# A change to a kernel

A Trainium2 kernel in raw Bass. Each change is traced through the code before it is run; then its result is given, and at the end why.

## The inputs

From the reference program:

~~~python
kernel_name = 'mk_gnn_preln_d1_gnn_r8_d2d58e'
_drawn_inputs = setup_inputs
def setup_inputs(seed: int=0):
    np.random.seed(seed)
    _w = jnp.asarray
    def _rec_inputs():
        import jax
        import jax.numpy as jnp
        _gk = jax.random.key(seed)
        x = -0.000202 + 1 * jax.random.normal(jax.random.fold_in(_gk, 1), (12500, 128), jnp.float32)
        src = jax.random.randint(jax.random.fold_in(_gk, 2), (200000,), 0, 12500, jnp.int32)
        dst = jax.random.randint(jax.random.fold_in(_gk, 3), (200000,), 0, 12500, jnp.int32)
        _o = jnp.argsort(dst, stable=True)
        src = src[_o]
        dst = dst[_o]
        edge_attr_128 = 0.000133148 + 1.00009 * jax.random.normal(jax.random.fold_in(_gk, 12), (200000, 128), jnp.float32)
        return (x, src, dst, edge_attr_128)
    x, src, dst, edge_attr_128 = _rec_inputs()
    def _L0_gnn_setup():
        import jax, jax.numpy as jnp
        import numpy as np
        N_NODES = 6250
        N_EDGES = 100000
        H = 128
        LN_EPS = 1e-05
        def _layernorm(h, gamma, beta):
            mu = jnp.mean(h, axis=-1, keepdims=True)
            var = jnp.mean(jnp.square(h - mu), axis=-1, keepdims=True)
            return gamma * (h - mu) * jax.lax.rsqrt(var + LN_EPS) + beta
        key = jax.random.key(seed)
        ks = jax.random.split(key, 8)
        x = jax.random.normal(ks[0], (N_NODES, H), dtype=jnp.float32)
        senders = jax.random.randint(ks[1], (N_EDGES,), 0, N_NODES, dtype=jnp.int32)
        receivers = jax.random.randint(ks[2], (N_EDGES,), 0, N_NODES, dtype=jnp.int32)
        edge_feat = jax.random.normal(ks[3], (N_EDGES, H), dtype=jnp.float32)
        lim = 1.0 / np.sqrt(3 * H)
        W1 = jax.random.uniform(ks[4], (3 * H, H), minval=-lim, maxval=lim, dtype=jnp.float32)
        b1 = jax.random.uniform(ks[5], (H,), minval=-lim, maxval=lim, dtype=jnp.float32)
        ln_gamma = jnp.ones((H,), dtype=jnp.float32)
        ln_beta = jnp.zeros((H,), dtype=jnp.float32)
        return {'x': x, 'senders': senders, 'receivers': receivers, 'edge_feat': edge_feat, 'W1': W1, 'b1': b1, 'ln_gamma': ln_gamma, 'ln_beta': ln_beta}
    _L0_gnn_all = _L0_gnn_setup()
    _L0_gnn_in = {k: v for k, v in _L0_gnn_all.items() if k in ('W1', 'b1', 'ln_gamma', 'ln_beta')}
    del _L0_gnn_all
    return {'x': x, 'src': src, 'dst': dst, 'edge_attr_128': edge_attr_128, 'L0_gnn_W1': _L0_gnn_in['W1'], 'L0_gnn_b1': _L0_gnn_in['b1'], 'L0_gnn_ln_gamma': _L0_gnn_in['ln_gamma'], 'L0_gnn_ln_beta': _L0_gnn_in['ln_beta']}
def setup_inputs(seed=0):
    import zlib
    import numpy as np
    out = dict(_drawn_inputs(seed))
    spreads = {'L0_gnn_ln_gamma': (1.0, 0.2), 'L0_gnn_ln_beta': (0.0, 0.1)}
    factors = {}
    for name, (base, spread) in spreads.items():
        noise = np.random.default_rng([zlib.crc32(name.encode()), seed]).standard_normal(out[name].shape)
        drawn = base * np.exp(spread * noise) if base else spread * noise
        out[name] = jnp.asarray(drawn.astype(out[name].dtype))
    for name, factor in factors.items():
        out[name] = (out[name] * factor).astype(out[name].dtype)
    return out
~~~

## The kernel

This version passes the check below. Parts that the changes do not touch are left out, as marked.

~~~python
from contextlib import ExitStack
import concourse.bass as bass
from concourse import mybir
F32 = mybir.dt.float32
I32 = mybir.dt.int32
ALU = mybir.AluOpType
ACT = mybir.ActivationFunctionType
AX = mybir.AxisListType
P = 128
H = 128
EPS = 1e-5
SUB = 4
GROUP = P * SUB
UNROLL = 4
WIN = 64
# ... lines 16 to 18 left out
AHEAD = 5
WIDE = 512
CHUNK = 7
SHARED = 3
def past(value, n):
    return not isinstance(value, int) or value >= n
def build(nc, x, src, dst, edge_attr, w1, b1, gamma, beta, out):
    N, E = x.shape[0], edge_attr.shape[0]
    BLOCKS = -(-N // P)
    LAST_ROWS = N - (BLOCKS - 1) * P
    FULL_GROUPS = E // GROUP
    GROUPS = -(-E // GROUP)
    ROUNDS = -(-GROUPS // UNROLL)
    TAIL_START = E - GROUP
    TAIL_DONE = (FULL_GROUPS * GROUP - TAIL_START) // SUB
    QUADS = 4
    ROWS = -(-GROUPS // QUADS)
    ID_ROWS = QUADS * ROWS
    PER_GROUP = P // UNROLL
    CHUNKS = BLOCKS // CHUNK
    ALL_BLOCKS = ROUNDS - 1 + AHEAD
# ... lines 40 to 43 left out
    EARLY_AT = AHEAD + 3
    LEFT = GROUPS - (ROUNDS - 1) * UNROLL
    assert BLOCKS == ROUNDS and CHUNKS % 2 == 0 and CHUNKS * CHUNK == BLOCKS and CHUNKS >= 6
# ... lines 47 to 49 left out
    assert LEFT == 3 and WIDES * WIDE <= ALL_BLOCKS * P and AHEAD <= CHUNK
    assert PER_GROUP * (UNROLL - 1) + LEAD + WIN <= 3 * P
# ... lines 52 to 55 left out
    with ctx:
        def sb(name, shape, dt=F32):
            return ctx.enter_context(nc.sbuf_tensor(name, shape, dt))
        def bank(name):
            return ctx.enter_context(nc.psum_tensor(name, [P, 512], F32))
        def sem(name):
            return ctx.enter_context(nc.semaphore(name))
        x_all = sb("x_all", [P, ALL_BLOCKS, H])
        aggr = sb("aggr", [P, ALL_BLOCKS * P])
        src_f = sb("src_f", [P, ID_ROWS, SUB])
        dst_f = sb("dst_f", [P, ID_ROWS, SUB])
        base_all = sb("base_all", [P, ID_ROWS])
        base_i = sb("base_i", [1, ID_ROWS], I32)
        scale_all = sb("scale_all", [P, ALL_BLOCKS])
# ... lines 70 to 76 stand in the diff
        w_b = sb("w_b", [P, H])
        w_c = sb("w_c", [P, H])
        b1_all = sb("b1_all", [P, H])
# ... lines 80 to 88 stand in the diff
        pair_sum = sb("pair_sum", [P, CHUNK, 2])
        pair_gap = sb("pair_gap", [P, CHUNK])
        gap_sq = sb("gap_sq", [P, CHUNK])
        four_var = sb("four_var", [P, CHUNK])
        deviation = sb("deviation", [P, CHUNK])
        ids_at = ALL_BLOCKS * P - 2 * QUADS * GROUP
        ids_f = aggr[:, ids_at:].rearrange("p (a q e) -> p a q e", a=2, q=QUADS)
        ids_i = aggr[:, ids_at:].bitcast(I32).rearrange("p (a q e) -> p a q e", a=2, q=QUADS)
# ... lines 97 to 101 left out
        edges = sb("edges", [P, UNROLL, GROUP])
        a_rows = sb("a_rows", [P, UNROLL, SUB, H])
        b_win = sb("b_win", [P, UNROLL, H])
        picks = sb("picks", [P, UNROLL, SUB], I32)
        onehot = sb("onehot", [P, 4, SUB, P])
        edge_cols = sb("edge_cols", [P, 2, GROUP])
        onehot_cols = sb("onehot_cols", [P, 2, GROUP])
# ... lines 109 to 112 left out
        early_picks = sb("early_picks", [P, EARLY_GROUPS, SUB], I32)
# ... lines 114 to 131 left out
        ps_hot = [bank("ps_hot0"), bank("ps_hot1")]
        ps_pre = [bank("ps_pre0"), bank("ps_pre1")]
        ps_sum = bank("ps_sum")
        ps_fin = bank("ps_fin")
        ps_sums = [ps_sum[:, 0:WIN], ps_fin[:, P:P + WIN]]
        ps_total = [ps_fin[:, 0:P], ps_edge[0][:, 0:P]]
        ps_hb, ps_b = ps_fin[:, 2 * P:3 * P], ps_fin[:, 3 * P:4 * P]
# ... lines 139 to 144 stand in the diff
        s_w_a = sem("s_w_a")
        s_weights = sem("s_weights")
        s_ids = [sem("s_ids_src"), sem("s_ids_dst")]
        s_x = [sem("s_x0"), sem("s_x1")]
        s_pad = sem("s_pad")
        s_const = sem("s_const")
# ... lines 151 to 166 left out
        s_h_cols = sem("s_h_cols")
        s_tab = sem("s_tab")
        s_a_kept = [sem("s_a_kept_dve"), sem("s_a_kept_act")]
        s_a_stored = [sem("s_a_stored0"), sem("s_a_stored1")]
# ... lines 171 to 177 stand in the diff
        s_b_win = [sem(f"s_b_win{u}") for u in range(UNROLL)]
        s_a_rows = [[sem(f"s_a_rows{u}_{k}") for k in range(SUB)] for u in range(UNROLL)]
        s_picks = sem("s_picks")
# ... lines 181 to 187 stand in the diff
        s_z = sem("s_z")
        s_msg = sem("s_msg")
        s_sum = sem("s_sum")
        s_added = sem("s_added")
# ... lines 192 to 235 left out
        def first_block(c):
            return 0 if isinstance(c, int) and c == CHUNKS - 1 else c * CHUNK + CHUNK
        def node_rows(tensor, c):
            return tensor[bass.ds(first_block(c) * P, CHUNK * P), :].rearrange("(b p) f -> p b f", p=P)
        def a_tile(c, par):
            return centred[:, 0, :, :] if isinstance(c, int) and c == CHUNKS - 1 else a_out[:, par, :, :]
        def group_rows(start):
            return edge_attr[bass.ds(start, GROUP), :].rearrange("(p k) f -> p (k f)", p=P)
        def start_of(i, u):
            if isinstance(i, int) and i * UNROLL + u >= FULL_GROUPS:
                return TAIL_START
            return i * (UNROLL * GROUP) + u * GROUP
        def x_block(b):
            return x_all[:, bass.ds(b, 1), :].rearrange("p o f -> p (o f)")
        def before(i, u):
            return (i, u - 1) if u else (i - 1, UNROLL - 1)
        def after(i, u, n):
            return (i, u + n) if u + n < UNROLL else (i + 1, u + n - UNROLL)
        @block.sync
        def _(sp):
            def load_x(c, par):
                if not isinstance(c, int) or c != CHUNKS - 2:
                    sp.dma_start(x_all[:, bass.ds(first_block(c), CHUNK), :], node_rows(x, c)).then_inc(s_x[par], 16)
# ... lines 259 to 266 left out
            def load_ids(a, ids):
                full = FULL_GROUPS - (QUADS - 1) * ROWS
                sp.dma_start(ids_i[0:ROWS, a, 0:QUADS - 1, :],
                             ids[0:(QUADS - 1) * ROWS * GROUP].rearrange("(q r e) -> r q e", q=QUADS - 1, r=ROWS)
                             ).then_inc(s_ids[a], 16)
                sp.dma_start(ids_i[0:full, a, QUADS - 1, :],
                             ids[(QUADS - 1) * ROWS * GROUP:FULL_GROUPS * GROUP].rearrange("(r e) -> r e", r=full)
# ... lines 274 to 280 left out
            def store_a(pair, par):
                c = pair * 2 + par
                sp.wait_ge(s_a_kept[1], c + 1)
                if isinstance(c, int) and c >= CHUNKS - SHARED:
                    sp.wait_ge(s_a_kept[0], c - CHUNKS + SHARED + 1)
                sp.dma_start(node_rows(table_a, c), a_tile(c, par)).then_inc(s_a_stored[par], 16)
            load_x(0, 0)
            sp.dma_start(early_picks[:, :, :],
                         src[0:EARLY_GROUPS * EARLY * UNROLL * GROUP].rearrange(
# ... lines 290 to 293 left out
            load_ids(1, dst)
# ... lines 295 to 298 left out
            for tile, row in ((b1_all, b1), (gamma_all, gamma), (beta_all, beta)):
                sp.dma_start(tile[:, :], row.rearrange("(o f) -> o f", o=1).to_broadcast([P, H])
# ... lines 301 to 305 left out
            with sp.Fori(0, CHUNKS // 2 - 1 - X_LEAD) as pair:
# ... lines 307 to 309 left out
            for par in range(2):
                store_a(CHUNKS // 2 - 1 - X_LEAD, par)
                next_x(CHUNKS // 2 - 1, par)
            with sp.Fori(CHUNKS // 2 - X_LEAD, CHUNKS // 2 - 2) as pair:
                for par in range(2):
                    store_a(pair, par)
            for c in range(CHUNKS - 4, CHUNKS):
                store_a(c // 2, c % 2)
            sp.wait_ge(s_planned, 2)
            crooked = sp.value_load(flag[0:1, 0:1], min_val=0, max_val=ID_ROWS)
            with sp.If(crooked < 1):
                def step(i, u):
# ... lines 322 to 335 stand in the diff
                def round_(i):
                    for u in range(UNROLL):
                        step(i, u)
                    sp.wait_ge(s_out, i - 2)
                    sp.dma_start(out[bass.ds((i - 3) * P, P), :], out_rows[:, 0, :]).then_inc(s_out_stored, 16)
                def load_early(s):
# ... lines 342 to 344 left out
                    sp.dma_start(a_rows[:, UNROLL - 1, :, :],
                                 table_early[bass.ds(s * (SUB * P), SUB * P), :].rearrange("(k p) f -> p k f", p=P)
# ... lines 347 to 364 left out
            with sp.Else():
# ... lines 366 to 370 left out
                with sp.Fori(1, FULL_GROUPS) as g:
                    load(g, g * GROUP)
                load(FULL_GROUPS, TAIL_START)
                with sp.Fori(0, BLOCKS - 1) as b:
                    sp.wait_ge(s_out, b + 1)
                    sp.dma_start(out[bass.ds(b * P, P), :], out_rows[:, 0, :]).then_inc(s_out_stored, 16)
                sp.wait_ge(s_out, BLOCKS)
                sp.dma_start(out[(BLOCKS - 1) * P:N, :], out_rows[0:LAST_ROWS, 0, :]).then_inc(s_out_stored, 16)
                sp.wait_ge(s_out_stored, BLOCKS * 16)
        @block.gpsimd
        def _(pool):
            pool.memset(ident[:, :], 0.0).then_inc(s_const, 1)
# ... lines 383 to 390 stand in the diff
            pool.iota(count[:, :], pattern=[[1, WIDE]], base=0, channel_multiplier=0,
                      allow_small_or_imprecise_dtypes=True).then_inc(s_pad, 1)
            def gather_early(s):
                for k in range(SUB):
                    at = (EARLY_AT + s * SUB + k) * P
                    pool.indirect_dma_start(
                        aggr[:, at:at + P], None, x[:, :],
                        bass.IndirectOffsetOnAxis(ap=early_picks[:, s, k:k + 1], axis=0),
# ... lines 399 to 409 left out
            pool.tensor_tensor(diagonal[0:ROWS, :, 0:ROWS],
                               ident[0:ROWS, 0:ROWS].unsqueeze(1).to_broadcast([ROWS, QUADS, ROWS]),
                               lowest[0:ROWS, :].unsqueeze(2).to_broadcast([ROWS, QUADS, ROWS]), ALU.mult
# ... lines 413 to 415 left out
            pool.tensor_tensor(b_first[:, :, :], b_first[:, :, :],
                               b1_all[:, :].unsqueeze(1).to_broadcast([P, AHEAD, H]), ALU.add
# ... lines 418 to 420 left out
            for par in range(2):
                pool.wait_ge(s_a_stored[par], (CHUNKS // 2) * 16)
            with pool.If(crooked < 1):
                def step(i, u):
# ... lines 425 to 428 left out
                    for k in range(SUB):
                        pool.indirect_dma_start(
                            a_rows[:, u, k, :], None, table_a[:, :],
                            bass.IndirectOffsetOnAxis(ap=picks[:, u, k:k + 1], axis=0),
# ... lines 433 to 448 left out
            with pool.Else():
                pool.wait_ge(s_b_stored, ROUNDS * 16)
                with pool.Fori(0, GROUPS) as g:
                    pool.wait_ge(g_picks, (g + 1) * 2)
                    pool.sem_inc(s_gate_pool, 1)
                    for k in range(SUB):
                        pool.indirect_dma_start(
                            a_rows[:, 0, k, :], None, table_a[:, :],
                            bass.IndirectOffsetOnAxis(ap=picks[:, 0, k:k + 1], axis=0),
                        ).then_inc(g_rows[k], 16)
                        pool.indirect_dma_start(
                            a_rows[:, 1, k, :], None, table_b[:, :],
                            bass.IndirectOffsetOnAxis(ap=picks[:, 1, k:k + 1], axis=0),
                        ).then_inc(g_rows[SUB + k], 16)
# ... lines 463 to 469 stand in the diff
                                      ids_f[0:ROWS, a, q, k::SUB], ident[0:ROWS, 0:ROWS])
                mm.then_inc(s_ids_turned, 1)
            def turn_chunk(c, par):
                pe.wait_ge(s_centred, c + 1)
                if past(c, 2):
                    pe.wait_ge(s_h_cols, c - 1)
                for k in range(CHUNK):
                    mm = pe.transpose(ps_turn[par][k // 4][:, (k % 4) * P:(k % 4 + 1) * P],
                                      centred[:, par, k, :], ident[:, :])
                mm.then_inc(s_turned, 1)
            def table_chunk(c, par):
# ... lines 481 to 483 left out
                if isinstance(c, int) and c - 2 >= CHUNKS - SHARED:
                    pe.wait_ge(s_a_kept[0], c - 1 - CHUNKS + SHARED)
                for k in range(CHUNK):
                    mm = pe.matmul(ps_tab[par][k // 4][:, (k % 4) * H:(k % 4 + 1) * H],
                                   h_cols[:, par, k, :], w_a[:, :], start=True, stop=True)
                mm.then_inc(s_tab, 1)
# ... lines 490 to 495 left out
            with pe.Fori(2, CHUNKS // 2 - 1) as pair:
# ... lines 497 to 499 left out
            for c in range(CHUNKS - 2, CHUNKS):
                turn_chunk(c, c % 2)
                table_chunk(c - 1, (c - 1) % 2)
            table_chunk(CHUNKS - 1, 1)
            for k in range(AHEAD):
                mm = pe.matmul(ps_first[k // 4][:, (k % 4) * H:(k % 4 + 1) * H],
                               h_cols[:, 1, k, :], w_b[:, :], start=True, stop=True)
            mm.then_inc(s_b_first, 1)
            pe.wait_ge(s_cast[0], 1)
            for a in range(2):
                pe.wait_ge(s_a_kept[a], (SHARED, CHUNKS)[a] - 1)
# ... lines 511 to 516 left out
            for q in range(QUADS):
                mm = pe.matmul(ps_bad, bad[0:ROWS, q:q + 1], ones[0:ROWS, 0:1],
                               start=(q == 0), stop=(q == QUADS - 1))
            mm.then_inc(s_plan, 1)
            pe.wait_ge(s_cast[0], 3)
            turn_ids(0, 1)
            for a in range(2):
                pe.wait_ge(s_a_kept[a], (SHARED, CHUNKS)[a])
# ... lines 525 to 536 left out
            def turn_total(b, place=0):
# ... lines 538 to 540 left out
                pe.transpose(ps_total[place], staged[:, place, :], ident[:, :]).then_inc(s_fin_turned, 1)
            def turn_hb(j):
# ... lines 543 to 545 left out
                pe.transpose(ps_hb, hb_rows[:, :], ident[:, :]).then_inc(s_hb_turned, 1)
# ... lines 547 to 549 left out
            with pe.If(crooked < 1):
                def turn(i, u):
                    g = i * UNROLL + u
                    pe.wait_ge(s_edges[u], (i + 1) * 16)
                    if past(g, 2):
                        pe.wait_ge(s_edge_cols, g - 1)
                    for k in range(SUB):
# ... lines 557 to 568 stand in the diff
                    pe.wait_ge(s_hot_cols, g + 1)
                    pe.wait_ge(s_b_win[u], (i + 1) * 16)
                    if past(g, 2):
                        pe.wait_ge(s_z, g - 1)
# ... lines 573 to 583 stand in the diff
                    for k in range(SUB):
                        mm = pe.matmul(ps_sums[u % 2], msg[:, u % 2, k, :], onehot[:, u, k, 0:WIN],
                                       start=(k == 0), stop=(k == SUB - 1))
                    mm.then_inc(s_sum, 1)
                def turn_early(r):
                    pe.wait_ge(s_e_norm, r + 1)
                    pe.wait_ge(s_added, r * UNROLL + 1)
                    pe.transpose(ps_early, e_norm[:, :], ident[:, :]).then_inc(s_e_turned, 1)
# ... lines 592 to 595 left out
                def round_(i, groups=UNROLL, early=False, early_before=False):
                    last = groups < UNROLL
                    for u in range(groups):
                        if not (last and u == groups - 1):
                            turn(*after(i, u, 1))
# ... lines 601 to 605 left out
                        if u == 2:
# ... lines 607 to 610 left out
                            if not last:
# ... lines 612 to 635 left out
            with pe.Else():
# ... lines 637 to 641 left out
                with pe.Fori(0, GROUPS) as g:
                    pe.wait_ge(g_edges, (g + 1) * 16)
                    for k in range(SUB):
                        mm = pe.transpose(ps_edge[0][:, k * P:(k + 1) * P],
                                          edges[:, 0, k * H:(k + 1) * H], ident[:, :])
                    mm.then_inc(g_turned, 1)
                    pe.wait_ge(g_cols, g + 1)
                    for k in range(SUB):
                        mm = pe.matmul(ps_pre[0][:, k * H:(k + 1) * H], edge_cols[:, 0, k * P:(k + 1) * P],
                                       w_c[:, :], start=True, stop=True)
                    mm.then_inc(g_pre, 1)
                    with pe.Fori(0, WIDES) as w:
# ... lines 654 to 656 left out
                        for k in range(SUB):
                            mm = pe.matmul(ps_sum[:, :], msg[:, 0, k, :], onehot[:, k, :, :],
                                           start=(k == 0), stop=(k == SUB - 1))
                        mm.then_inc(g_sum, 1)
                turn_total(0)
                with pe.Fori(1, BLOCKS) as b:
# ... lines 663 to 669 stand in the diff
                    act.wait_ge(s_scale, c)
                act.activation(deviation[:, :], four_var[:, :], ACT.Sqrt, bias=eps[:, 0:1], scale=0.25
                               ).then_inc(s_dev, 1)
            def h_columns(c, par):
# ... lines 674 to 676 left out
                act.activation(h_cols[:, par, 0:4, :].rearrange("p b n -> p (b n)"), ps_turn[par][0][:, :], ACT.Relu)
                act.activation(h_cols[:, par, 4:CHUNK, :].rearrange("p b n -> p (b n)"),
                               ps_turn[par][1][:, 0:(CHUNK - 4) * P], ACT.Relu).then_inc(s_h_cols, 1)
            def keep_a(c, par, half):
                act.wait_ge(s_tab, c + 1)
                if isinstance(c, int) and c == CHUNKS - 1:
                    act.wait_ge(s_turned, CHUNKS - 1)
                elif past(half, 1):
                    act.wait_ge(s_a_stored[par], half * 16)
                act.wait_ge(s_scale, c + 1)
                for k in range(4 if isinstance(c, int) and c >= CHUNKS - SHARED else 0, CHUNK):
                    ins = act.activation(a_tile(c, par)[:, k, :], ps_tab[par][k // 4][:, (k % 4) * H:(k % 4 + 1) * H],
                                         ACT.Copy, scale=scale_all[:, bass.ds(first_block(c) + k, 1)])
                ins.then_inc(s_a_kept[1], 1)
            def cast_ids(a, first):
                act.wait_ge(s_ids[a], ID_LOADS * 16)
                act.activation(ids_f[0:ROWS, a, first:, :], ids_i[0:ROWS, a, first:, :], ACT.Copy
                               ).then_inc(s_cast[a], 1)
            def keep_ids(a, ids, at, quads):
                for q in quads:
                    act.wait_ge(s_ids_turned, at + q + 1)
                    act.activation(ids[:, q * ROWS:(q + 1) * ROWS, :].rearrange("p r k -> p k r"),
                                   ps_ids[a][q][:, 0:SUB * ROWS].rearrange("p (k r) -> p k r", k=SUB),
                                   ACT.Copy).then_inc(s_ids_kept, 1)
# ... lines 701 to 709 left out
            with act.Fori(2, CHUNKS // 2 - 1) as pair:
# ... lines 711 to 715 left out
            for c in range(CHUNKS - 2, CHUNKS):
# ... lines 717 to 719 left out
            for c in range(CHUNKS - 2, CHUNKS):
                keep_a(c, c % 2, c // 2)
            act.wait_ge(s_b_first, 1)
            for k in range(AHEAD):
                ins = act.activation(b_first[:, k, :], ps_first[k // 4][:, (k % 4) * H:(k % 4 + 1) * H],
                                     ACT.Copy, scale=scale_all[:, k:k + 1])
# ... lines 726 to 730 left out
            act.dma_start(table_b[0:AHEAD * P, :].rearrange("(b p) f -> p b f", p=P), b_first[:, :, :]
# ... lines 732 to 736 left out
            def h_of(rows, b):
                return act.activation(rows, x_block(b), ACT.Relu, bias=shift_all[:, bass.ds(b, 1)],
                                      scale=scale_all[:, bass.ds(b, 1)])
# ... lines 740 to 743 left out
            def stage(b, place=0):
                if place == 0 and past(b, 1):
                    act.wait_ge(s_fin_turned, b)
                act.activation(staged[:, place, :], aggr[:, bass.ds(b * P, P)], ACT.Copy).then_inc(s_staged, 1)
# ... lines 748 to 753 left out
            def h_ahead(j):
                if past(j, 1):
                    act.wait_ge(s_hb_turned, j)
                h_of(hb_rows[:, :], j + AHEAD).then_inc(s_hb, 1)
            def store_b(j):
                act.wait_ge(s_b_kept, j + 1)
                act.dma_start(table_b[bass.ds((j + AHEAD) * P, P), :], b_rows[:, :]).then_inc(s_b_stored, 16)
            with act.If(crooked < 1):
                def columns(i, u):
                    g = i * UNROLL + u
                    act.wait_ge(s_edge_turned, g + 1)
# ... lines 765 to 772 stand in the diff
                def early_deviation(r):
                    act.wait_ge(s_e_moments, r + 1)
                    if past(r, 1):
                        act.wait_ge(s_e_scale, r)
# ... lines 777 to 782 left out
                def keep_early(r):
# ... lines 784 to 786 left out
                    act.activation(e_rows[:, :], ps_early_a, ACT.Copy).then_inc(s_e_rows, 1)
                def store_early(r):
                    act.wait_ge(s_e_rows, r + 1)
                    act.dma_start(table_early[bass.ds(r * P, P), :], e_rows[:, :]).then_inc(s_e_stored, 16)
                def round_(i, groups=UNROLL, early=False, early_before=False):
                    last = groups < UNROLL
                    for u in range(groups):
                        if not (last and u == groups - 1):
                            columns(*after(i, u, 1))
# ... lines 796 to 806 left out
                        if u == 1:
# ... lines 808 to 811 left out
                            if not last:
# ... lines 813 to 832 left out
            with act.Else():
# ... lines 834 to 838 left out
                with act.Fori(0, GROUPS) as g:
                    act.wait_ge(g_turned, g + 1)
                    act.activation(edge_cols[:, 0, :], ps_edge[0][:, :], ACT.Copy).then_inc(g_cols, 1)
# ... lines 842 to 852 left out
        def _(dve):
            def moments(c, par, half):
                loads = 2 if isinstance(c, int) and c == CHUNKS - 2 else 1
                dve.wait_ge(s_x[par], (half + loads) * 16)
                for k in range(CHUNK):
                    ins = dve.bn_stats(halves[:, k, :], x_block(first_block(c) + k))
                ins.then_inc(s_vec, 1)
            def means(c):
                dve.wait_ge(s_vec, c * 3 + 2)
                dve.tensor_scalar(mean_all[:, bass.ds(first_block(c), CHUNK)], pair_sum[:, :, 0], 0.5, None,
                                  ALU.mult)
                dve.tensor_tensor(gap_sq[:, :], pair_gap[:, :], pair_gap[:, :], ALU.mult).then_inc(s_vec, 1)
            def sums(c):
# ... lines 866 to 868 left out
                dve.tensor_tensor(pair_sum[:, :, :], halves[:, :, 1:3], halves[:, :, 4:6], ALU.add)
                dve.tensor_tensor(pair_gap[:, :], halves[:, :, 1], halves[:, :, 4], ALU.subtract).then_inc(s_vec, 1)
            def centre(c, par):
                blocks = bass.ds(first_block(c), CHUNK)
# ... lines 873 to 875 left out
                dve.scalar_tensor_tensor(out=four_var[:, :], in0=pair_sum[:, :, 1], scalar=4.0 / H,
                                         in1=gap_sq[:, :], op0=ALU.mult, op1=ALU.add).then_inc(s_var, 1)
                if past(c, 2):
                    dve.wait_ge(s_turned, c - 1)
                dve.tensor_tensor(centred[:, par, :, :], x_all[:, blocks, :],
                                  mean_all[:, blocks].unsqueeze(2).to_broadcast([P, CHUNK, H]), ALU.subtract
                                  ).then_inc(s_centred, 1)
            def scale(c):
                dve.wait_ge(s_dev, c + 1)
                dve.reciprocal(scale_all[:, bass.ds(first_block(c), CHUNK)], deviation[:, :]).then_inc(s_scale, 1)
            def keep_a(c, par):
                dve.wait_ge(s_scale, c + 1)
                dve.wait_ge(s_tab, c + 1)
                if c == CHUNKS - 1:
                    dve.wait_ge(s_turned, CHUNKS - 1)
                else:
                    dve.wait_ge(s_a_stored[par], (c // 2) * 16)
                dve.tensor_tensor(a_tile(c, par)[:, 0:4, :], ps_tab[par][0][:, :].rearrange("p (b f) -> p b f", b=4),
                                  scale_all[:, bass.ds(first_block(c), 4)].unsqueeze(2).to_broadcast([P, 4, H]),
# ... lines 895 to 901 left out
            def pick(i, u):
                dve.tensor_copy(picks[:, u, :], src_f[:, bass.ds(i * UNROLL + u, 1), :].rearrange("p o k -> p (o k)")
                                ).then_inc(s_picks, 1)
            def extreme(to, q, op):
# ... lines 906 to 914 stand in the diff
                means(c)
                if c == 0:
                    centre(c, c)
            for c in range(4):
                step(c, c % 2, c // 2 + 1)
            with dve.Fori(2, CHUNKS // 2 - 2) as pair:
                for par in range(2):
                    step(pair * 2 + par, par, pair + 1)
            for c in range(CHUNKS - 4, CHUNKS - 2):
                step(c, c % 2, c // 2 + 1)
            centre(CHUNKS - 1, 1)
            dve.wait_ge(s_cast[1], 1)
            scale(CHUNKS - 2)
# ... lines 928 to 930 left out
            keep_a(CHUNKS - 3, 1)
            scale(CHUNKS - 1)
            for q in range(2):
                extreme(highest, q, ALU.max)
            keep_a(CHUNKS - 2, 0)
            keep_a(CHUNKS - 1, 1)
# ... lines 937 to 943 stand in the diff
            dve.tensor_tensor(even[0:ROWS, :], lowest[0:ROWS, :], even[0:ROWS, :], ALU.subtract
                              ).then_inc(s_range, 1)
            dve.wait_ge(s_range, 4)
            dve.tensor_scalar(highest[0:ROWS, :], highest[0:ROWS, :], float(WIN), None, ALU.is_ge
# ... lines 948 to 956 left out
                pick(0, u)
            dve.wait_ge(s_plan, 1)
            dve.tensor_copy(flag[:, :], ps_bad).then_inc(s_planned, 1)
            dve.tensor_copy(base_i[:, :], ps_base[0:1, 0:ID_ROWS]).then_inc(s_planned, 1)
# ... lines 961 to 967 stand in the diff
                dve.wait_ge(s_ids_kept, 2 * QUADS)
                dve.memset(dst_f[0:TAIL_DONE, FULL_GROUPS, :], -1.0).then_inc(s_rel, 1)
                dve.wait_ge(s_rel, 1)
            def hb_columns(j):
# ... lines 972 to 975 left out
            def keep_b(j):
                dve.wait_ge(s_b_tab, j + 1)
                dve.wait_ge(s_b_stored, (j + 1) * 16)
                dve.tensor_tensor(b_rows[:, :], ps_b, b1_all[:, :], ALU.add).then_inc(s_b_kept, 1)
            def add_beta(b, place=0):
                if place == 0 and past(b, 1):
                    dve.wait_ge(s_out, b)
                dve.tensor_tensor(x_beta[:, place, :], x_block(b), beta_all[:, :], ALU.add).then_inc(s_x_beta, 1)
            def add_h(b, place=0):
# ... lines 985 to 989 left out
                dve.tensor_tensor(total[:, place, :], ps_total[place], h_again[:, place, :], ALU.add
# ... lines 991 to 1000 left out
            def finish(b, place=0):
# ... lines 1002 to 1008 left out
                dve.scalar_tensor_tensor(out=out_rows[:, place, :], in0=scaled[:, place, :],
                                         scalar=o_scale[:, place:place + 1], in1=x_beta[:, place, :],
                                         op0=ALU.mult, op1=ALU.add).then_inc(s_out, 1)
            with dve.If(crooked < 1):
                def one_hot(i, u):
                    if past(i, 1):
                        dve.wait_ge(s_sum, (i - 1) * UNROLL + u + 1)
                    dve.tensor_tensor(
# ... lines 1017 to 1024 stand in the diff
                    if loaded is not None:
                        dve.wait_ge(s_early_loaded, loaded * 16)
                    else:
# ... lines 1028 to 1031 left out
                    dve.tensor_tensor(msg[:, u % 2, :, :].rearrange("p k f -> p (k f)"), ps_pre[u % 2][:, :],
                                      a_rows[:, u, :, :].rearrange("p k f -> p (k f)"), ALU.add).then_inc(s_z, 1)
                def base_of(g):
                    return dve.value_load(base_i[0:1, bass.ds(g, 1)], min_val=0, max_val=N - 1)
                def add_sums(i, u, base=None):
                    g = i * UNROLL + u
                    if base is None:
                        base = base_of(g)
# ... lines 1040 to 1042 left out
                    at = aggr[:, bass.ds(base, WIN)]
                    dve.tensor_tensor(at, ps_sums[u % 2], at, ALU.add).then_inc(s_added, 1)
                def early_moments(r):
                    raw = aggr[:, bass.ds((r + EARLY_AT) * P, P)]
# ... lines 1047 to 1053 left out
                def early_normalise(r):
                    raw = aggr[:, bass.ds((r + EARLY_AT) * P, P)]
                    dve.wait_ge(s_e_scale, r + 1)
                    if past(r, 1):
                        dve.wait_ge(s_e_turned, r)
# ... lines 1059 to 1070 stand in the diff
                            early_scale(i)
                        add_a(i, u, turn, loaded if u == UNROLL - 1 else None)
                        if not last and not (isinstance(i, int) and i == ROUNDS - 2 and u >= LEFT):
                            pick(i + 1, u)
# ... lines 1075 to 1081 left out
                        if u == 2:
                            if past(i, 2):
                                add_beta(i - 2)
                                add_h(i - 2)
                            if not last:
                                hb_columns(i)
# ... lines 1088 to 1100 stand in the diff
                    round_(s * EARLY + EARLY - 1, None, early=early, loaded=s + 1)
                for i in range(3):
                    round_(i, i + 1, early=True)
                with dve.Fori(3, EARLY - 1) as i:
# ... lines 1105 to 1112 left out
                base = base_of(GROUPS - 1)
# ... lines 1114 to 1116 left out
                add_sums(ROUNDS - 1, LEFT - 1, base)
# ... lines 1118 to 1121 left out
            with dve.Else():
                mask()
                dve.memset(aggr[:, :], 0.0).then_inc(g_added, 1)
# ... lines 1125 to 1130 left out
                with dve.Fori(0, GROUPS) as g:
                    senders = src_f[:, bass.ds(g, 1), :].rearrange("p o k -> p (o k)")
                    receivers = dst_f[:, bass.ds(g, 1), :].rearrange("p o k -> p (o k)")
# ... lines 1134 to 1139 left out
                    dve.tensor_tensor(z, ps_pre[0][:, :], a_rows[:, 0, :, :].rearrange("p k f -> p (k f)"),
                                      ALU.add).then_inc(g_z, 1)
                    dve.wait_ge(g_z, g + 1)
                    dve.tensor_tensor(z, z, a_rows[:, 1, :, :].rearrange("p k f -> p (k f)"), ALU.add
                                      ).then_inc(g_z2, 1)
                    with dve.Fori(0, WIDES) as w:
                        for k in range(SUB):
                            ins = dve.tensor_scalar(onehot[:, k, :, :].rearrange("p k n -> p (k n)"), count[:, :],
                                                    receivers[:, k:k + 1], None, ALU.is_equal)
                        ins.then_inc(g_hot, 1)
                        dve.wait_ge(g_hot, g * WIDES + w + 1)
                        dve.tensor_scalar(receivers, receivers, -float(WIDE), None, ALU.add).then_inc(g_rel, 1)
                        dve.wait_ge(g_sum, g * WIDES + w + 1)
                        at = aggr[:, bass.ds(w * WIDE, WIDE)]
                        dve.tensor_tensor(at, ps_sum[:, :], at, ALU.add).then_inc(g_added, 1)
# ... lines 1155 to 1163 left out
_INS = ["x", "src", "dst", "edge_attr_128", "L0_gnn_W1", "L0_gnn_b1", "L0_gnn_ln_gamma", "L0_gnn_ln_beta"]
# ... lines 1165 to 1180 left out
~~~

## The check

Each version is built for the chip and then run in the instruction-level simulator with its race detector on. The run must end, and the outputs must be finite and agree with the reference within bounds. A version can fail by a data race, a semaphore race, a deadlock, NaN or inf, wrong values, a read of memory that it has not written, or a refusal by the build. The simulator fills memory that was never written with NaN and refuses most reads of bytes that still belong to an earlier tile. The race detector takes semaphore waits and drains, with what follows from them, as order. Queue order serves between TensorE's matmuls and transposes, except in the row-tile case below; on another engine it does not order a compute instruction's write after an earlier compute instruction's read, whatever the distance. It also counts as data races, when nothing orders them, two engines on one PSUM bank and 32-partition quadrant, reads included; two matmuls from different row tiles of one tiling mode into one bank and quadrant; and two Pool instructions in which different Q7 cores both read or both write the same 16 partitions, the cores being counted from each operand's start partition. A wait on an engine's compute instruction covers its earlier compute instructions. Most reads of SBUF or PSUM bytes last written under another tensor's name are refused, padding included.

## Change 1, to the kernel above

~~~diff
--- before.py
+++ after.py
@@ -70,7 +70,7 @@
         shift_all = sb("shift_all", [P, ALL_BLOCKS])
         ident = sb("ident", [P, P])
         ones = sb("ones", [P, P])
-        zeros = sb("zeros", [P, P])
+        part = sb("part", [P, 1])
         eps = sb("eps", [P, 1])
         count = sb("count", [P, WIDE])
         w_a = sb("w_a", [P, H])
@@ -80,9 +80,11 @@
         gamma_all = sb("gamma_all", [P, H])
         beta_all = sb("beta_all", [P, H])
         flag = sb("flag", [1, 1], I32)
-        centred = sb("centred", [P, 2, CHUNK, H])
+        space = sb("space", [P, 4 * CHUNK * H])
+        centred = space[:, 0:2 * CHUNK * H].rearrange("p (a b f) -> p a b f", a=2, b=CHUNK)
+        h_cols = space[:, 2 * CHUNK * H:].rearrange("p (a b n) -> p a b n", a=2, b=CHUNK)
+        dst_win = space[0:WIN, 0:UNROLL * GROUP].bitcast(I32).rearrange("w (u e) -> w u e", u=UNROLL)
         mean_all = sb("mean_all", [P, BLOCKS])
-        h_cols = sb("h_cols", [P, 2, CHUNK, P])
         a_out = sb("a_out", [P, 2, CHUNK, H])
         b_first = sb("b_first", [P, AHEAD, H])
         halves = sb("halves", [P, CHUNK, 6])
@@ -139,6 +141,7 @@
         ps_early, ps_early_a = ps_sum[:, P:2 * P], ps_sum[:, 2 * P:3 * P]
         ps_turn = [[ps_edge[0], ps_edge[1]], [ps_hot[0], ps_hot[1]]]
         ps_tab = [[ps_pre[0], ps_pre[1]], [ps_sum, ps_fin]]
+        ps_count, ps_zero = ps_hot[0][:, 0:WIN], ps_hot[0][:, WIN:WIN + 1]
         ps_first = ps_hot
         ps_base, ps_bad = ps_edge[0], ps_edge[1][0:1, 0:1]
         ps_ids = [[ps_pre[0], ps_pre[1], ps_sum, ps_fin], [ps_hot[0], ps_hot[1], ps_edge[0], ps_edge[1]]]
@@ -171,7 +174,6 @@
         s_b_first = sem("s_b_first")
         s_b_first_kept = sem("s_b_first_kept")
         s_b_stored = sem("s_b_stored")
-        s_zero = sem("s_zero")
         s_gate_pool = sem("s_gate_pool")
         s_gate_dve = sem("s_gate_dve")
         s_edges = [sem(f"s_edges{u}") for u in range(UNROLL)]
@@ -181,7 +183,8 @@
         s_rel = sem("s_rel")
         s_hot = sem("s_hot")
         s_edge_turned = sem("s_edge_turned")
-        s_hot_turned = sem("s_hot_turned")
+        s_dst_win = [sem(f"s_dst_win{u}") for u in range(UNROLL)]
+        s_count_kept = sem("s_count_kept")
         s_edge_cols = sem("s_edge_cols")
         s_hot_cols = sem("s_hot_cols")
         s_pre = sem("s_pre")
@@ -322,14 +325,21 @@
                     g = i * UNROLL + u
                     if past(i, 1):
                         sp.wait_ge(s_edge_turned, g - UNROLL + 1)
+                        sp.wait_ge(s_hot_cols, g - UNROLL + 1)
                     sp.dma_start(edges[:, u, :], group_rows(start_of(i, u))).then_inc(s_edges[u], 16)
+                    start = start_of(i, u)
+                    sp.dma_start(dst_win[:, u, :],
+                                 dst[bass.ds(start, GROUP)].rearrange("(o e) -> o e", o=1).to_broadcast([WIN, GROUP])
+                                 ).then_inc(s_dst_win[u], 16)
                     if past(i, 1):
                         sp.wait_ge(s_pre, g - UNROLL + 1)
                     if u == 0:
                         sp.wait_ge(s_b_stored, 16 if isinstance(i, int) and i < 2 else (i - 1) * 16)
                     base = sp.value_load(base_i[0:1, bass.ds(g, 1)], min_val=0, max_val=N - 1)
                     sp.dma_start(b_win[0:WIN, u, :], table_b[bass.ds(base, WIN), :]).then_inc(s_b_win[u], 16)
-                sp.wait_ge(s_zero, 1)
+                for par in range(2):
+                    sp.wait_ge(s_a_stored[par], (CHUNKS // 2) * 16)
+                sp.wait_ge(s_b_first, 1)
                 for i in range(3):
                     for u in range(UNROLL):
                         step(i, u)
@@ -383,8 +393,10 @@
             pool.memset(ones[:, :], 1.0).then_inc(s_const, 1)
             pool.iota(even[:, :], pattern=[[ROWS * PER_GROUP, QUADS]], base=0, channel_multiplier=PER_GROUP,
                       allow_small_or_imprecise_dtypes=True).then_inc(s_const, 1)
+            pool.iota(part[:, :], pattern=[[0, 1]], base=0, channel_multiplier=1,
+                      allow_small_or_imprecise_dtypes=True).then_inc(s_const, 1)
             pool.memset(eps[:, :], EPS).then_inc(s_const, 1)
-            pool.wait_ge(s_const, 4)
+            pool.wait_ge(s_const, 5)
             pool.affine_select(out=ident[:, :], in_=ident[:, :], compare_op=ALU.not_equal, fill=1.0,
                                base=0, pattern=[[-1, P]], channel_multiplier=1).then_inc(s_const, 1)
             pool.memset(x_all[:, BLOCKS - 1:ALL_BLOCKS, :], 0.0).then_inc(s_pad, 1)
@@ -463,7 +475,7 @@
                     pool.wait_ge(g_z2, g + 1)
         @block.tensor
         def _(pe):
-            pe.wait_ge(s_const, 5)
+            pe.wait_ge(s_const, 6)
             def turn_ids(a, q):
                 for k in range(SUB):
                     mm = pe.transpose(ps_ids[a][q][:, k * ROWS:(k + 1) * ROWS],
@@ -557,12 +569,6 @@
                         mm = pe.transpose(ps_edge[u % 2][:, k * P:(k + 1) * P],
                                           edges[:, u, k * H:(k + 1) * H], ident[:, :])
                     mm.then_inc(s_edge_turned, 1)
-                    pe.wait_ge(s_hot, g + 1)
-                    if past(g, 2):
-                        pe.wait_ge(s_hot_cols, g - 1)
-                    for k in range(SUB):
-                        mm = pe.transpose(ps_hot[u % 2][:, k * P:(k + 1) * P], onehot[:, u, k, :], ident[:, :])
-                    mm.then_inc(s_hot_turned, 1)
                 def products(i, u):
                     g = i * UNROLL + u
                     pe.wait_ge(s_edge_cols, g + 1)
@@ -573,11 +579,12 @@
                     for k in range(SUB):
                         to = ps_pre[u % 2][:, k * H:(k + 1) * H]
                         pe.matmul(to, edge_cols[:, u % 2, k * P:(k + 1) * P], w_c[:, :], start=True, stop=False)
-                        mm = pe.matmul(to, onehot_cols[:, u % 2, k * P:(k + 1) * P], b_win[:, u, :],
+                        mm = pe.matmul(to, onehot_cols[0:WIN, u % 2, k * P:(k + 1) * P], b_win[0:WIN, u, :],
                                        start=False, stop=True)
                     mm.then_inc(s_pre, 1)
                 def sums(i, u):
                     g = i * UNROLL + u
+                    pe.wait_ge(s_hot, g + 1)
                     pe.wait_ge(s_msg, g + 1)
                     if past(g, 2):
                         pe.wait_ge(s_added, g - 1)
@@ -663,7 +670,7 @@
                     turn_total(b)
         @block.scalar
         def _(act):
-            act.wait_ge(s_const, 5)
+            act.wait_ge(s_const, 6)
             def deviate_chunk(c):
                 act.wait_ge(s_var, c + 1)
                 if past(c, 1):
@@ -765,8 +772,6 @@
                     if past(g, 2):
                         act.wait_ge(s_pre, g - 1)
                     act.activation(edge_cols[:, u % 2, :], ps_edge[u % 2][:, :], ACT.Copy).then_inc(s_edge_cols, 1)
-                    act.wait_ge(s_hot_turned, g + 1)
-                    act.activation(onehot_cols[:, u % 2, :], ps_hot[u % 2][:, :], ACT.Copy).then_inc(s_hot_cols, 1)
                 def relu(i, u):
                     act.wait_ge(s_z, i * UNROLL + u + 1)
                     act.activation(msg[:, u % 2, :, :], msg[:, u % 2, :, :], ACT.Relu).then_inc(s_msg, 1)
@@ -906,9 +911,6 @@
                 return dve.tensor_reduce(to[0:ROWS, q:q + 1], ids_f[0:ROWS, 1, q, :], AX.X, op)
             dve.memset(scale_all[:, BLOCKS:ALL_BLOCKS], 0.0)
             dve.memset(shift_all[:, BLOCKS:ALL_BLOCKS], 0.0)
-            dve.memset(zeros[:, :], 0.0)
-            dve.memset(b_win[:, :, :], 0.0)
-            dve.memset(onehot[:, :, :, :], 0.0).then_inc(s_zero, 1)
             for c in range(2):
                 moments(c, c, 0)
                 sums(c)
@@ -937,7 +939,7 @@
             for q in range(2, QUADS):
                 ins = extreme(highest, q, ALU.max)
             ins.then_inc(s_range, 1)
-            dve.wait_ge(s_const, 5)
+            dve.wait_ge(s_const, 6)
             dve.wait_ge(s_range, 2)
             dve.tensor_tensor(highest[0:ROWS, :], highest[0:ROWS, :], lowest[0:ROWS, :], ALU.subtract
                               ).then_inc(s_range, 1)
@@ -961,7 +963,6 @@
             dve.tensor_copy(base_all[:, :], ps_base[:, 0:ID_ROWS]).then_inc(s_planned, 1)
             dve.wait_ge(s_planned, 3)
             crooked = dve.value_load(flag[0:1, 0:1], min_val=0, max_val=ID_ROWS)
-            dve.wait_ge(s_zero, 1)
             dve.wait_ge(s_pad, 2)
             dve.wait_ge(s_early_raw, EARLY_ROWS * 16)
             def mask():
@@ -1017,8 +1018,16 @@
                         onehot[:, u, :, 0:WIN],
                         dst_f[:, bass.ds(i * UNROLL + u, 1), :].rearrange("p o k -> p (o k)").unsqueeze(2)
                         .to_broadcast([P, SUB, WIN]),
-                        count[:, 0:WIN].unsqueeze(1).to_broadcast([P, SUB, WIN]),
+                        ps_count.unsqueeze(1).to_broadcast([P, SUB, WIN]),
                         ALU.is_equal).then_inc(s_hot, 1)
+                def hot_columns(i, u):
+                    g = i * UNROLL + u
+                    dve.wait_ge(s_dst_win[u], (i + 1) * 16)
+                    if past(g, 2):
+                        dve.wait_ge(s_pre, g - 1)
+                    dve.tensor_scalar(onehot_cols[0:WIN, u % 2, :].rearrange("w (k p) -> w k p", k=SUB),
+                                      dst_win[:, u, :].rearrange("w (p k) -> w k p", k=SUB),
+                                      base_all[0:WIN, bass.ds(g, 1)], None, ALU.is_equal).then_inc(s_hot_cols, 1)
                 def add_a(i, u, turn, loaded):
                     g = i * UNROLL + u
                     dve.wait_ge(s_pre, g + 1)
@@ -1059,12 +1068,14 @@
                     dve.tensor_scalar(e_norm[:, :], raw, e_moments[:, 0:1], e_scale[:, 0:1],
                                       ALU.subtract, ALU.mult).then_inc(s_e_norm, 1)
                 def clear(j):
-                    dve.tensor_copy(aggr[:, bass.ds((j + AHEAD) * P, P)], zeros[:, :])
+                    dve.tensor_copy(aggr[:, bass.ds((j + AHEAD) * P, P)], ps_zero.to_broadcast([P, P]))
                 def round_(i, turn, groups=UNROLL, early=False, loaded=None):
                     last = groups < UNROLL
                     for u in range(groups):
                         if not (last and u + 2 >= groups):
                             one_hot(*after(i, u, 2))
+                        if not (last and u == groups - 1):
+                            hot_columns(*after(i, u, 1))
                         if u == 0 and early:
                             early_moments(i)
                         if u == 2 and early:
@@ -1088,13 +1099,19 @@
                         if u == 3 and past(i, 2):
                             finish(i - 2)
                 mask()
+                dve.tensor_copy(ps_count, count[:, 0:WIN])
+                dve.memset(ps_zero, 0.0).then_inc(s_count_kept, 1)
                 dve.tensor_tensor(dst_f[:, :, :], dst_f[:, :, :],
                                   base_all[:, :].unsqueeze(2).to_broadcast([P, ID_ROWS, SUB]),
                                   ALU.subtract).then_inc(s_rel, 1)
                 dve.memset(aggr[:, 0:AHEAD * P], 0.0)
                 dve.wait_ge(s_rel, 2)
+                dve.tensor_scalar(base_all[:, :], base_all[:, :], part[:, 0:1], None, ALU.add).then_inc(s_rel, 1)
+                dve.wait_ge(s_count_kept, 1)
                 one_hot(0, 0)
                 one_hot(0, 1)
+                dve.wait_ge(s_rel, 3)
+                hot_columns(0, 0)
                 def rounds(s, early):
                     with dve.Fori(0, EARLY - 1) as j:
                         round_(s * EARLY + j, s * (EARLY - 1) + j + 1, early=early)
~~~

### Trace

1. Hunks in order.
 - `zeros` goes; `part` [128,1] comes.
 - `centred` and `h_cols` become views of `space` [128,3584]; `dst_win` is an I32 view of partitions 0:64, columns 0:2048.
 - `ps_count` is `ps_hot[0]` columns 0:64, `ps_zero` column 64.
 - `s_zero` and `s_hot_turned` go; `s_dst_win[u]` and `s_count_kept` come.
 - SP `step` adds an `s_hot_cols` wait and a broadcast DMA of `dst`; its prologue waits on `s_a_stored` and `s_b_first`.
 - Pool adds an iota; printed `s_const` waits move from 5 to 6 (Pool's own from 4 to 5).
 - PE drops the onehot transposes, multiplies over 64 rows, and `sums` waits on `s_hot`.
 - ACT drops the copy into `onehot_cols`.
 - DVE drops three memsets, reads the count and the zero from PSUM, adds `part` to `base_all`, and gains `hot_columns`.

2. Sizes: 391 groups, 390 full, 98 rounds, 14 chunks, ID_ROWS 392. SBUF loses `zeros`, 512 bytes per partition, and gains 4. No space question arises.

3. Does `dst_win` overwrite live bytes? Its columns 0:2048 cover all of `centred` (0:1792) and the first 256 of `h_cols[:, 0]`. Last users are the store of chunk 13 out of `centred[:, 0]`, the transposes of `centred[:, 1]`, and `table_chunk(12)` reading `h_cols[:, 0]`. SP waits for both `s_a_stored` at 7*16=112, which covers the store, and for `s_b_first` at 1, which stands after every `turn_chunk` and `table_chunk` on PE. The producers on DVE and ACT lie behind those. All views belong to one tensor, `space`, so no foreign name owns the bytes. This closes with those waits, for the printed users.

4. Is a `dst_win` slot refilled too early? Group 0 writes slot 0 and brings `s_dst_win[0]` to 16. `hot_columns(0,0)` waits for 16 and raises `s_hot_cols` to 1. SP's `step(1,0)`, g=4, waits `s_hot_cols >= 1` before refilling. At g=200 the wait is 197, meaning groups 0 to 196, and group 196 was the slot's last user. Only one DMA per semaphore is in flight, so a count of (i+1)*16 means the data landed.

5. Do the values match? `edges` puts edge p*4+k of a group at partition p, slot k. `dst_win[:, u, :].rearrange("w (p k) -> w k p", k=SUB)` picks the same edge, written to column k*128+p. The scalar is base+w on partition w, so row w is one exactly where dst equals base+w. int32 is converted to fp32, exact below 2^24, and ids are below 12500. The former transpose gave the same matrix in rows 0:64, except for the tail group's repeated edges.

6. The tail group, 390, starts at 199488, and its first 192 edges were done before. `mask` puts -1 into `dst_f`, but `dst_win` is unmasked. Those edges therefore get a b term, finite and harmless: `sums` multiplies `msg` by `onehot`, still built from masked `dst_f`, where -1-base equals no count. Dropped edges contribute zero.

7. `base_all` is changed in place after being read by the `dst_f` subtraction. Same-queue order would not protect that write. `s_rel` is 1 after `mask` and 2 after the subtraction; `dve.wait_ge(s_rel, 2)` stands before the add. The add makes it 3, and `dve.wait_ge(s_rel, 3)` stands before `hot_columns(0, 0)`. `part` is ready through `s_const` 6. Scalars and output both start at partition 0.

8. Is `ps_hot[0]` free for DVE? Earlier users are turns, `ps_first` and the ids of a=1, q=0. `mask` waits `s_ids_kept >= 8`, all ACT copies, and a wait on an ACT instruction covers the earlier `ps_first` reads. PE's writes preceded those copies. After the removed transposes no printed line in this branch touches the bank. The Trainium skill's PSUM page allows VectorE fp32 writes and one PSUM tensor input per instruction; `one_hot` has `ps_count` only and `clear` has `ps_zero` only. `s_count_kept` 1 orders both writes before the first read. Broadcast reads are of written columns.

9. `onehot_cols` slot u%2: `hot_columns` for g waits `s_pre >= g-1`, so products g-2 have read it. Products wait `s_hot_cols >= g+1`. Rows 64:128 of `onehot_cols` and `b_win` are no longer written and no longer read, since both operands are sliced 0:WIN. The 64-row matmul starts at row 0, as does the 128-row one before it, so it is not another row tile of one mode; TensorE queue order holds. `onehot` beyond column 64 is unread here, and the Else branch fills it before use.

10. Does `hot_columns` stall DVE for ever? At group g DVE builds g+1, waiting `s_pre >= g`, which `add_a(g-1)` has met already, and for SP's load of g+1. That load needs `s_hot_cols >= g-2`, met earlier. At u=3 the load belongs to round i+1, after SP's `sp.wait_ge(s_out, i - 2)`; `finish(i-3)` was issued in round i-1. So no cycle appears. The waits inside `load_early` and its place in SP's rounds are left out, and a wait there on `s_z` of the current group would matter; it cannot be judged.

11. Last trips: round 96 at u=3 builds 388; round 97 has three groups, building 389 at u=0, 390 at u=1, none at u=2. Every product has its columns.

12. Removed waits. Without `s_hot` in `turn`, does PE write `ps_edge[1]` before ACT's id copy is over? `turn(0,0)` already wrote `ps_edge[0]`, another id bank, before that wait, so some earlier order existed for it; the lines that would cover `ps_edge[1]` are left out. Products wait on `s_edge_cols` and `s_hot_cols`, which lie behind the id copies. For `sums`, `s_hot` is now waited directly. `s_zero` guarded only memsets that are gone; the `scale_all` memsets stay covered by later DVE signals.

13. `s_const` now reaches 6 with the affine_select last, and the PE, ACT and DVE waits agree. A Pool wait of its own before `diagonal` is left out.

14. Weighed: no printed line fails. The riskiest new access is the `dst_win` DMA over `centred` and `h_cols`, closed by `sp.wait_ge(s_b_first, 1)` together with the two `s_a_stored` waits. What remains is the unseen order for `ps_edge[1]` and for `load_early`. The forecast is a pass.

Verdict before the run: it passes the check (chance of passing: 72 in 100).

### Result

The version passed the check. It also gave the right result on a Trainium2 chip.

## Why change 1 passed

A near version failed with a data race:

~~~text
PsumBankConflict: PSUM bank conflict (core 0): PE WRITE(ps_sum) and the earlier DVE READ(ps_sum) both use PSUM bank 6, partitions 0-31, and nothing orders them: the earlier instruction is DVE instruction #237 and engine PE is only synchronized with DVE instructions through #235.
Prior Instruction I-4176 : DVE TensorTensor out=[dt.float32@onehot_set+1536:[[2048, 128], [128, 4], [1, 64]]] in=[dt.float32@dst_f_set+12:[[1568, 128], [1, 4], [0, 64]], dt.float32@ps_sum_set+384:[[512, 128], [0, 4], [1, 64]]] op=AluOpType.is_equal  update:S[s_hot]++1
[cut]
~~~

From that version to this one (the hunks that bear on the fault; 16 others are left out):

~~~diff
--- before.py
+++ after.py
@@ -137,7 +140,7 @@
         ps_hb, ps_b = ps_fin[:, 2 * P:3 * P], ps_fin[:, 3 * P:4 * P]
         ps_early, ps_early_a = ps_sum[:, P:2 * P], ps_sum[:, 2 * P:3 * P]
-        ps_count, ps_zero = ps_sum[:, 3 * P:3 * P + WIN], ps_sum[:, 3 * P + WIN:3 * P + WIN + 1]
         ps_turn = [[ps_edge[0], ps_edge[1]], [ps_hot[0], ps_hot[1]]]
         ps_tab = [[ps_pre[0], ps_pre[1]], [ps_sum, ps_fin]]
+        ps_count, ps_zero = ps_hot[0][:, 0:WIN], ps_hot[0][:, WIN:WIN + 1]
         ps_first = ps_hot
         ps_base, ps_bad = ps_edge[0], ps_edge[1][0:1, 0:1]
@@ -559,10 +570,4 @@
                                           edges[:, u, k * H:(k + 1) * H], ident[:, :])
                     mm.then_inc(s_edge_turned, 1)
-                    pe.wait_ge(s_hot, g + 1)
-                    if past(g, 2):
-                        pe.wait_ge(s_hot_cols, g - 1)
-                    for k in range(SUB):
-                        mm = pe.transpose(ps_hot[u % 2][:, k * P:(k + 1) * P], onehot[:, u, k, :], ident[:, :])
-                    mm.then_inc(s_hot_turned, 1)
                 def products(i, u):
                     g = i * UNROLL + u
@@ -767,6 +773,4 @@
                         act.wait_ge(s_pre, g - 1)
                     act.activation(edge_cols[:, u % 2, :], ps_edge[u % 2][:, :], ACT.Copy).then_inc(s_edge_cols, 1)
-                    act.wait_ge(s_hot_turned, g + 1)
-                    act.activation(onehot_cols[:, u % 2, :], ps_hot[u % 2][:, :], ACT.Copy).then_inc(s_hot_cols, 1)
                 def relu(i, u):
                     act.wait_ge(s_z, i * UNROLL + u + 1)
~~~

The likeliest break is the constant parked in PSUM. `one_hot` reads `ps_count` and `clear` reads `ps_zero` throughout the rounds, so no other engine may use that bank there unordered. The line that keeps it right is `ps_count, ps_zero = ps_hot[0][:, 0:WIN], ps_hot[0][:, WIN:WIN + 1]`. It works only because the same change removes the transposes into `ps_hot[u % 2]` from `turn` and the ACT copy out of it. `mask()` first waits `s_ids_kept` at 8, behind the id copies.

The near version kept the constant in `ps_sum[:, 3 * P:3 * P + WIN]`, beside `ps_sums[0]`. Its message names a DVE is_equal reading ps_sum at offset 384, with output offset 1536 (slot 3) and `dst_f` offset 12 (group 3). The PE write is not named; likely it is `sums` of group 0. That waits for the message of group 0, produced after `add_a` of group 0, while `one_hot` of group 3 is issued later. PE was synchronised only through #235; the read is #237.

Disjoint columns do not help. The message and the Trainium skill's PSUM page agree that accesses by two engines conflict per bank and 32-partition quadrant.

The trace in hindsight. Step 8 decided it: it found `ps_hot[0]` unused by PE and ACT in this branch and ordered the first write through `s_ids_kept`. The recount agrees: 192 repeated tail edges, `s_hot_cols` 197 at g=200, `s_rel` 1, 2, 3, and `s_const` 6. Step 14 ranked the `dst_win` overlay as riskiest; the near run failed at the bank instead, which step 8 had covered. Step 12 on `ps_edge[1]`, step 10 on `load_early` and step 13 on the wait before `diagonal` rested on left-out lines. The result settles these doubts for the run made: no race was reported and no hang occurred.

To carry over. When a constant read every round is moved into PSUM, list every other engine's use of that whole bank during those rounds, not just of the columns, and check that each is gone or ordered by a wait.
